# A change to a kernel

A Trainium2 kernel in raw Bass. Each change is traced through the code before it is run; then its result is given, and at the end why.

## The inputs

The reference program's inputs, by name, type and shape:

~~~text
L0_attn_x: float32 [4, 1024, 256]
L0_attn_miu_x: float32 [1, 1, 256]
L0_attn_lam: float32 [5, 1, 1, 256]
L0_attn_A: float32 [256, 160]
L0_attn_Bp: float32 [5, 32, 256]
L0_attn_td_miu: float32 [1, 1, 256]
L0_attn_tdA: float32 [256, 64]
L0_attn_tdB: float32 [64, 256]
L0_attn_u: float32 [4, 64]
L0_attn_Wk: float32 [256, 256]
L0_attn_Wv: float32 [256, 256]
L0_attn_Wr: float32 [256, 256]
L0_attn_Wo: float32 [256, 256]
L0_attn_Wg1: float32 [256, 160]
L0_attn_Wg2: float32 [160, 256]
L0_attn_gamma: float32 [256]
L0_attn_beta: float32 [256]
L0_ffn_Wr: float32 [256, 8]
L0_ffn_br: float32 [8]
L0_ffn_W1: float32 [8, 256, 512]
L0_ffn_b1: float32 [8, 512]
L0_ffn_W2: float32 [8, 512, 256]
L0_ffn_b2: float32 [8, 256]
~~~

## The kernel

This version passes the check below. Parts that the changes do not touch are left out, as marked.

~~~python
from contextlib import ExitStack
import numpy as np
import concourse.bass as bass
from concourse import mybir
F32 = mybir.dt.float32
F32R = mybir.dt.float32r
I32 = mybir.dt.int32
U32 = mybir.dt.uint32
ALU = mybir.AluOpType
ACT = mybir.ActivationFunctionType
AX = mybir.AxisListType
P = 128
NB, T, C = 4, 1024, 256
TOK = NB * T
CC = C // P
HEAD = 64
H2 = P // HEAD
NT = TOK // P
NCH = T // P
HID, E = 512, 8
HC = HID // P
LORA, NS = 32, 5
GR = NS * LORA
TDR = 64
# ... lines 25 to 27 left out
LEAF = 64
LEVELS = [0, 1, 2, 4, 8, 16, 32]
UB = NB // 2
UN = UB * P
# ... lines 32 to 36 left out
MX, TDM, UU, LAM = [CC * n for n in range(4)]
NVEC = LAM + CC * NS
IDN, TRI, ONE = 0, P, 2 * P
SPARE = 3 * P
LOW = SPARE + 1
NCONST = LOW + 1
# ... lines 43 to 48 left out
COLS = CC * UN
CHUNK_TOT = sum(COLS // B for B in (1, 2, 4, 8, 16, 32, 64))
# ... lines 51 to 55 left out
NJ = 2 * NB
NSEG, PITCH, SEG = NB * NS, (NB * (T + 1)) // (NB * NS), 28
SHIFT = [4 + (P * c - 4) % NS for c in range(NCH)]
BASE = [(P * c + NS - f) // NS for c, f in enumerate(SHIFT)]
GSEG = NS * SEG
TC5 = NS * GSEG
GAP = 172
PAD, TAIL = 4, 184
NXT = CC * NB * (T + 1)
CSN, CRN = 64, 32
def seq(u, c):
    return 2 * c + u
def other(u, c):
    return (1, c) if u == 0 else (0, c + 1)
def nth(u, c, n):
    return 5 * seq(u, c) + n + 1
def program(nc, io):
    with ExitStack() as ctx:
        def sb(name, shape, dt=F32):
            return ctx.enter_context(nc.sbuf_tensor(name, shape, dt))
        xnf = sb("xnT", [P, PAD + NXT + TAIL])
        w1 = sb("w1", [P, E * CC * HID])
        w2 = sb("w2", [P, E * HC * C])
        b1c = sb("b1c", [P, E * HC])
        bst = sb("bst", [P, NS, C], F32R)
        tdA = sb("tdA", [P, CC, TDR])
# ... lines 82 to 88 left out
        con = sb("con", [P, NCONST])
        msk = sb("msk", [P, len(LEVELS), LEAF], U32)
        brr = sb("brr", [P, E])
        S = sb("S", [P, 2, UB * CC, P])
# ... lines 93 to 100 left out
        expert = sb("expert", [1, FT], I32)
        small = sb("small", [P, 96])
# ... lines 103 to 110 stand in the diff
        tgx = sb("tgx", [P, 2, UN], F32R)
        tw = sb("tw", [UB * TDR, P])
# ... lines 113 to 128 left out
        G2 = ctx.enter_context(nc.psum_tensor("G2", [P, 1024], F32))
        F2 = ctx.enter_context(nc.psum_tensor("F2", [P, 1024], F32))
        YB = ctx.enter_context(nc.psum_tensor("YB", [P, 1024], F32))
        G = [G2[:, 0:512], G2[:, 512:1024]]
        FA, FB = F2[:, 0:512], F2[:, 512:1024]
# ... lines 134 to 136 left out
        Y, BB = YB[:, 0:512], YB[:, 512:1024]
        xn_d = nc.dram_tensor("xn_d", [1 + TOK, C], F32, kind="Internal").ap()
# ... lines 139 to 145 stand in the diff
            "ru lev a gr big spread "
            "kT kt y sq S_dec sm S_new gg va gv gy yg ym yb z zt zc om o st0 st1 "
            "xs0 xs1 b20 b21 bp fxt fx fw fhm fh fym fy ys0 ys1 "
            "out").split()}
        def cvec(col, cc):
            return vec[:, col + cc:col + cc + 1]
# ... lines 152 to 154 left out
            return a.rearrange("p c b n -> p (c b n)")
        def heads(a):
            return a.rearrange("p (g i) -> p g i", i=HEAD)
        def bcast(a, n):
            return a.rearrange("p (g o) -> p g o", o=1).broadcast_to([a.shape[0], a.shape[1], n])
        xnT = xnf[:, PAD:PAD + NXT].rearrange("p (c b t) -> p c b t", c=CC, b=NB)
        ident = con[:, IDN:IDN + P]
        tgh = con[:, TRI:TRI + UN]
        aT = AT[:, 0].rearrange("p h c b n -> p (h c b n)")
        aT1 = AT[:, 1].rearrange("p h c b n -> p (h c b n)")
        rout = aT1[:, 0:NROUTE]
# ... lines 166 to 171 left out
        HAT = FAT + 2 * TC5
        codes_f = [w1[:, FAT + TC5 * k:FAT + TC5 * (k + 1)] for k in range(2)]
# ... lines 174 to 181 stand in the diff
        xdr = io["x"].rearrange("(j t p) c -> j p t c", j=NJ, t=4)
        ores = io["out"][0:TOK, :].rearrange("(u b k p) c -> k u p b c", u=2, b=UB, k=NCH)
        xkr = xn_d[1:1 + TOK, :].rearrange("(j t p) c -> j p t c", j=NJ, t=4)
        def xrow(j, shift):
            return xnT[:, :, j // 2, 512 * (j % 2) + shift:512 * (j % 2) + shift + 512]
# ... lines 187 to 189 left out
                    small[:, 24 + 12 * h:32 + 12 * h].rearrange("p (t k) -> p t k", t=4),
                    small[:, 32 + 12 * h:36 + 12 * h], small[:, 88 + 4 * h:92 + 4 * h])
        def pair_of(j):
            return G if j % 2 == 0 else [FA, FB]
        def tokens_of(c, cc, shift):
            at = PAD + cc * NB * (T + 1) + BASE[c] + shift - 1
# ... lines 196 to 201 stand in the diff
        def home(c):
            return YB if c % 2 == 0 else F2
        def kept(c, t):
            own = cd_d[2 * LORA * c:2 * LORA * (c + 1), NS * P * t:NS * P * (t + 1)]
            return own.rearrange("(x r) n -> r x n", x=2)
        def xunit(u, c, shift):
            return xnT[:, :, UB * u:UB * (u + 1), c * P + shift:c * P + shift + P]
# ... lines 209 to 214 left out
        def totals(u, B):
            at = 0 if B == 1 else sum(COLS // b for b in (1, 2, 4, 8, 16, 32, 64) if b < B)
            return D[:, u, at:at + COLS // B]
        USE = {n: i for i, n in enumerate(("m0", "m1", "tw", "m2", "d", "k", "m3", "v", "m4", "r", "tg"))}
# ... lines 219 to 222 left out
        def tensor_program(pe):
            def ln_transpose(j):
                pe.wait_ge(s["xna"], j + 1)
                pe.wait_ge(s["xnd"], j + 1)
                if j == 0:
                    pe.wait_ge(s["cn"], 16)
                elif j > 1:
# ... lines 230 to 234 left out
            def ln_logits(j):
                pe.wait_ge(s["tc"], j + 1)
                if j == 0:
                    pe.wait_ge(s["c1"], 48)
                for cc in range(CC):
                    for t in range(4):
                        i1 = pe.matmul(LL[LORA * t:LORA * (t + 1), j * P:(j + 1) * P], wrt[:, cc, :], xrow(j, 1)[:, cc, t * P:(t + 1) * P],
                                       start=(cc == 0), stop=(cc == 1), tile_position=(0, LORA * t))
                i1.then_inc(s["lg"])
            def logits_back():
                pe.wait_ge(s["lgc"], 1)
# ... lines 246 to 255 stand in the diff
                    for cc in range(CC):
                        for t in range(NB):
                            i1 = pe.matmul(home(c)[LORA * t:LORA * (t + 1), g * GAP:g * GAP + GSEG], wA[:, cc, LORA * g:LORA * (g + 1)],
                                           xxb[c % 2][:, cc, t * GSEG:(t + 1) * GSEG], start=(cc == 0), stop=(cc == 1), tile_position=(0, LORA * t))
                i1.then_inc(s["hm"])
            def counts():
                oh = flat(res[:, 0, :, :])[:, 256:512]
                pe.wait_ge(s["step"], 5)
                pe.matmul(L[1][:, 0:NT * E], con[:, TRI:TRI + P], oh, start=True, stop=True)
                pe.matmul(L[1][:, NT * E:2 * NT * E], con[:, ONE:ONE + P], oh, start=True, stop=True).then_inc(s["cnt"])
            def table(g):
                pe.wait_ge(s["att"], 3)
                pe.wait_ge(s["ohp"], g + 1)
                for t in range(8 * g, 8 * g + 8):
                    i1 = pe.matmul(FA[:, 0:2 * FT], at_row[:, t, :], at_tile[:, t, :], start=(t == 0), stop=(t == NT - 1))
                if g == 3:
                    i1.then_inc(s["inv"])
# ... lines 273 to 279 stand in the diff
                        pe.wait_ge(s["bst"], 2)
                        pe.wait_ge(s["tc"], NJ)
                elif n == 1:
                    if q:
                        pe.wait_ge(s["tg"], q)
                elif n == 2:
                    pe.wait_ge(s["m"], nth(u, c, 1))
                elif n == 3:
# ... lines 288 to 291 left out
                for cc in range(CC):
                    i1 = pe.matmul(bk[:, cc * UN:(cc + 1) * UN], bst[:, n, cc * P:(cc + 1) * P], cd[:, u, n, :].bitcast(F32R), start=True, stop=True)
                i1.then_inc(s["mm"])
            def decay_down(u, c):
                q = seq(u, c)
                pe.wait_ge(s["x"], nth(u, c, 0))
                pe.wait_ge(s["m"], nth(u, c, 0))
                bk = bank(u, c, "tw")
                for cc in range(CC):
                    for b in range(UB):
                        i1 = pe.matmul(bk[TDR * b:TDR * (b + 1), 0:P], tdA[:, cc, :], mixed_in(u, c, 0, cc)[:, b * P:(b + 1) * P],
                                       start=(cc == 0), stop=(cc == 1), tile_position=(0, TDR * b))
                i1.then_inc(s["tA"])
            def decay_up(u, c):
# ... lines 306 to 308 left out
                for cc in range(CC):
                    for h in range(H2):
                        for b in range(UB):
                            rows, at = slice(TDR * b, TDR * (b + 1)), slice(HEAD * h, HEAD * (h + 1))
# ... lines 313 to 325 left out
            def value(u, c):
                q = seq(u, c)
                pe.wait_ge(s["x"], nth(u, c, 2))
                pe.wait_ge(s["k"], q + 1)
                bk = bank(u, c, "v")
                for b in range(UB):
                    for cc in range(CC):
                        i1 = pe.matmul(bk[:, b * C:(b + 1) * C], mixture(u, c, 2)[:, cc, b, :], wv[:, cc, :], start=(cc == 0), stop=(cc == 1))
                i1.then_inc(s["vm"])
            def receptance(u, c):
                q = seq(u, c)
                pe.wait_ge(s["x"], nth(u, c, 3))
                pe.wait_ge(s["v"], q + 1)
                project(u, c, "r", wr, 3).then_inc(s["rm"])
            def gate_down(u, c):
                q = seq(u, c)
                pe.wait_ge(s["x"], nth(u, c, 4))
                pe.wait_ge(s["m"], nth(u, c, 4))
                bk = bank(u, c, "tg")
                for k in range(2):
                    for cc in range(CC):
                        i1 = pe.matmul(bk[:, k * UN:(k + 1) * UN], wg1[:, cc, k * P:(k + 1) * P], mixed_in(u, c, 4, cc), start=(cc == 0), stop=(cc == 1))
                i1.then_inc(s["gm"])
            def first_levels(u, c):
# ... lines 350 to 354 left out
                for cc in range(CC):
                    for b in range(UB):
                        for k in range(P // LEAF):
                            at = slice(LEAF * k, LEAF * (k + 1))
                            for h in range(H2):
                                rows = slice(HEAD * h, HEAD * (h + 1))
# ... lines 361 to 363 left out
            def level(u, c, li):
# ... lines 365 to 367 left out
                B = LEVELS[li]
                for cc in range(CC):
                    for b in range(UB):
                        for k in range(P // LEAF):
                            at = slice(LEAF * k, LEAF * (k + 1))
                            for h in range(H2):
                                rows = slice(HEAD * h, HEAD * (h + 1))
# ... lines 375 to 378 left out
            def block(u, c):
# ... lines 380 to 382 left out
                for cc in range(CC):
                    for b in range(UB):
                        for h in range(H2):
                            rows = slice(HEAD * h, HEAD * (h + 1))
# ... lines 387 to 400 left out
            def read_out(u, c, b):
# ... lines 402 to 413 left out
                for cc in range(CC):
                    at = b * C + cc * P
# ... lines 416 to 478 left out
            def down(f):
                pe.wait_ge(s["fh"], f + 1)
                if f == 0:
                    pe.wait_ge(s["ew2"], 128)
# ... lines 483 to 485 left out
            def half(h):
# ... lines 487 to 515 left out
                receptance(u, c + 1)
# ... lines 517 to 527 left out
                gate_down(u, c + 1)
                block(*v)
# ... lines 530 to 576 stand in the diff
            table(0)
            level(0, 0, 6)
            receptance(1, 0)
# ... lines 580 to 582 left out
            gate_down(1, 0)
            for h in range(NU - 2):
                half(h)
            c = NCH - 1
# ... lines 587 to 615 left out
        def vector_program(dve):
            def moments(j):
# ... lines 618 to 623 left out
                if j > 1:
                    dve.wait_ge(s["xna"], j - 1)
# ... lines 626 to 629 left out
                dve.tensor_scalar(rs, mv[:, :, 1], EPS_LN, None, ALU.add).then_inc(s["ve"])
            def normalise(j):
                st, mv, rs, nm = moments_of(j)
                dve.wait_ge(s["rs"], j + 1)
                dve.scalar_tensor_tensor(nm, mv[:, :, 0], -1.0, rs, ALU.mult, ALU.mult).then_inc(s["nm"])
                for t in (2, 3):
# ... lines 636 to 647 stand in the diff
                    dve.wait_ge(s[f"ck{c % 3}"], CSN * (c // 3))
                dve.tensor_tensor(codes_hl[c % 3][:, 1, :, :].bitcast(F32R), own_columns(c), codes_hl[c % 3][:, 0, :, :], ALU.subtract).then_inc(s["lo"])
            def logits():
                dve.wait_ge(s["lgt"], 1)
                dve.wait_ge(s["c1"], 48)
# ... lines 653 to 658 stand in the diff
            def centred():
# ... lines 660 to 662 left out
                dve.tensor_reduce(mwv, wv3, AX.X, ALU.add).then_inc(s["cst"])
                dve.wait_ge(s["cst"], 1)
                dve.tensor_scalar(mwv, mwv, 1.0 / HEAD, None, ALU.mult).then_inc(s["cst"])
# ... lines 666 to 668 left out
                at = slice(2 * LORA, 4 * LORA)
                dve.tensor_tensor(wg2x[at, :], raw[at, :], wg2x[at, :].bitcast(F32), ALU.subtract).then_inc(s["gx"])
                dve.wait_ge(s["cst"], 2)
                dve.tensor_tensor(wv3, wv3, bcast(mwv, HEAD), ALU.subtract).then_inc(s["wvc"])
# ... lines 673 to 679 left out
            def step(n, i1):
                i1.then_inc(s["step"])
                dve.wait_ge(s["step"], n)
            def less_maximum():
                dve.wait_ge(s["ls"], 1)
                step(1, dve.tensor_reduce(m1, Lg, AX.X, ALU.max))
                dve.tensor_tensor(ex, Lg, bcast(m1, E), ALU.subtract).then_inc(s["step"])
            def probabilities():
                dve.wait_ge(s["exp"], 1)
                step(3, dve.tensor_reduce(m1, ex, AX.X, ALU.add))
                dve.reciprocal(m1, m1).then_inc(s["step"])
            def largest():
                dve.wait_ge(s["step"], 4)
                dve.tensor_tensor(ex, ex, bcast(m1, E), ALU.mult).then_inc(s["ve"])
                dve.wait_ge(s["ve"], NJ + 1)
                dve.tensor_reduce(prob[:, :], ex, AX.X, ALU.max).then_inc(s["ve"])
                dve.wait_ge(s["ve"], NJ + 2)
                dve.tensor_tensor(oh, ex, bcast(prob[:, :], E), ALU.is_equal).then_inc(s["ve"])
                dve.wait_ge(s["ve"], NJ + 3)
                dve.wait_ge(s["c2"], 80)
                dve.tensor_tensor(oh, oh, rank8, ALU.mult).then_inc(s["ve"])
                dve.wait_ge(s["ve"], NJ + 4)
                dve.tensor_reduce(m1, oh, AX.X, ALU.max).then_inc(s["ve"])
                dve.wait_ge(s["ve"], NJ + 5)
                dve.tensor_tensor(oh, rank8, bcast(m1, E), ALU.is_equal).then_inc(s["step"])
            def totals_of_tiles():
                dve.wait_ge(s["step"], 6)
                for e in range(E):
                    i1 = dve.tensor_tensor_scan(ex[:, :, e], tot[:, :, e], tot[:, :, e], 0.0, ALU.add, ALU.bypass)
                step(7, i1)
            def tiles_of_experts():
                cnt = ex[:, NT - 1, :]
                cmp = lgs.rearrange("p (e j) -> p e j", e=E)
                tile_at = rout[:, TILE_AT:TILE_AT + E * NT].rearrange("p (e j) -> p e j", e=E)
                step(8, dve.tensor_tensor(cmp, bcast(cnt, NT), tile_at, ALU.is_gt))
                step(9, dve.tensor_reduce(tl, cmp, AX.X, ALU.add))
                step(10, dve.tensor_tensor_scan(en, tl, tl, 0.0, ALU.add, ALU.bypass))
                step(11, dve.tensor_tensor(tl, en, tl, ALU.subtract))
                step(12, dve.tensor_scalar(tl, tl, float(P), None, ALU.mult))
            def places():
                step(13, dve.tensor_tensor(pre, pre, ex, ALU.add))
                step(14, dve.tensor_tensor(pre, pre, tot, ALU.subtract))
                step(15, dve.tensor_tensor(pre, pre, tl.rearrange("p (o e) -> p o e", o=1).broadcast_to([P, NT, E]), ALU.add))
            def slots():
                step(16, dve.tensor_tensor(pre, pre, oh, ALU.mult))
                step(17, dve.tensor_reduce(m1, pre, AX.X, ALU.add))
                dve.tensor_copy(slot[:, :], m1).then_inc(s["slot"])
            def places_of_tiles():
# ... lines 728 to 796 left out
            def level(u, c, li):
# ... lines 798 to 807 left out
                else:
                    B = LEVELS[li]
# ... lines 810 to 836 left out
            def decay_state(u, c):
# ... lines 838 to 841 left out
                for h in range(H2):
                    rows = slice(HEAD * h, HEAD * (h + 1))
# ... lines 844 to 847 left out
            def add_state(u, c):
# ... lines 849 to 851 left out
                for h in range(H2):
                    rows = slice(HEAD * h, HEAD * (h + 1))
# ... lines 854 to 874 left out
            def gated(u, c):
# ... lines 876 to 878 left out
                dve.tensor_tensor(flat(z), flat(yn), BB[:, :], ALU.mult).then_inc(s["z"])
            def gate_terms(u, c):
                dve.wait_ge(s["th"], seq(u, c) + 1)
                rest = tg[:, u, UN:2 * UN]
                dve.scalar_tensor_tensor(tgx[:, u, :], tgh, con[:, LOW:LOW + 1], rest, ALU.mult, ALU.add).then_inc(s["tx"])
            def expert_out(f):
# ... lines 885 to 888 left out
                dve.scalar_tensor_tensor(ys[:, f % 2, :], FB[:, 0:C], of_row[:, f, 1:2], b2t[:, f % 2, :], ALU.mult, ALU.add).then_inc(s["fy"])
# ... lines 890 to 926 left out
            dve.wait_ge(s["z_pool"], 1)
# ... lines 928 to 994 stand in the diff
            levels(0, 0, 5)
# ... lines 996 to 1001 stand in the diff
            grow(0, 0, 64, 6)
# ... lines 1003 to 1005 left out
            c = NCH - 1
            gate_terms(1, c)
# ... lines 1008 to 1026 left out
        def scalar_program(act):
            def normalise(j):
                st, mv, rs, nm = moments_of(j)
                act.wait_ge(s["nm"], j + 1)
                for t in range(2):
                    i1 = act.activation(xtok[:, 4 * j + t, :], xall[:, 4 * j + t, :], ACT.Identity, bias=nm[:, t:t + 1], scale=rs[:, t:t + 1])
                i1.then_inc(s["xna"])
            def columns(j):
                act.wait_ge(s["tr"], j + 1)
                for cc in range(CC):
# ... lines 1037 to 1050 stand in the diff
                    act.wait_ge(s["lo"], c - 1)
                act.activation(codes_f[c % 2].rearrange("p (t g) -> p t g", g=NS),
                               home(c)[:, 0:NS * GAP].rearrange("p (g t) -> p t g", g=NS)[:, 0:GSEG, :], ACT.Tanh).then_inc(s["h"])
                act.wait_ge(s["h"], c + 1)
                if c > 2:
                    act.wait_ge(s[f"ck{c % 3}"], CSN * (c // 3))
                act.activation(codes_hl[c % 3][:, 0, :, :].bitcast(F32R), own_columns(c), ACT.Copy).then_inc(s["hi"])
# ... lines 1058 to 1066 stand in the diff
                    i1 = act.activation(flat(res[:, 1, :, :])[:, 256 * n:256 * (n + 1)], L[1][:, 256 * n:256 * (n + 1)], ACT.Copy)
                i1.then_inc(s["step"])
            def exponentials():
                ex = flat(res[:, 0, :, :])[:, 0:256]
                act.wait_ge(s["step"], 2)
                act.activation(ex, ex, ACT.Exp).then_inc(s["exp"])
            def decay_down(u, c):
                q = seq(u, c)
                act.wait_ge(s["tA"], q + 1)
                if q:
                    act.wait_ge(s["tB"], q)
                act.activation(tw[:, :], bank(u, c, "tw")[:, 0:P], ACT.Tanh).then_inc(s["tw"])
            def decay(u, c):
                q = seq(u, c)
                act.wait_ge(s["tB"], q + 1)
                if q > 1:
                    act.wait_ge(s["gr"], NGROW * (q - 2) + 1)
                for cc in range(CC):
                    i1 = act.activation(D[:, u, cc * UN:(cc + 1) * UN].rearrange("p (b n) -> p b n", b=UB), both(u, c)[:, :, cc * P:(cc + 1) * P],
                                        ACT.Exp, bias=cvec(TDM, cc))
                i1.then_inc(s["d"])
            def value(u, c):
                q = seq(u, c)
                act.wait_ge(s["vm"], q + 1)
                if q > 1:
                    act.wait_ge(s["sm"], q - 1)
                act.activation(flat(V[:, u, :, :]), bank(u, c, "v")[:, :], ACT.Copy).then_inc(s["v"])
            def receptance(u, c):
                q = seq(u, c)
                act.wait_ge(s["rm"], q + 1)
                if q > 1:
                    act.wait_ge(s["y"], q - 1)
                act.activation(flat4(R[:, u]), bank(u, c, "r")[:, :], ACT.Copy).then_inc(s["r"])
            def gate_down(u, c):
# ... lines 1101 to 1104 left out
                act.activation(tg[:, u, :], bank(u, c, "tg")[:, :], ACT.Tanh).then_inc(s["tg"])
# ... lines 1106 to 1108 left out
                act.activation(tgh.bitcast(F32R), tg[:, u, UN:2 * UN], ACT.Copy).then_inc(s["th"])
            def bonus(u, c):
                q = seq(u, c)
                act.wait_ge(s["r"], q + 1)
                if q:
                    act.wait_ge(s["lev"], NPAIR * (q - 1) + 1)
                for cc in range(CC):
                    act.activation(Ru[:, cc, :, :, 0:LEAF], R[:, u, cc, :, :].rearrange("p b (k n) -> p b k n", n=LEAF), ACT.Copy, scale=cvec(UU, cc))
                act.activation(Ru[:, :, :, :, LEAF:WIDE].rearrange("p c b k n -> p (c b k) n"),
                               flat4(R[:, u]).rearrange("p (g n o) -> p g n o", n=LEAF // 2, o=2)[:, :, :, 1], ACT.Copy).then_inc(s["ru"])
# ... lines 1119 to 1124 left out
            def spread(u, c):
                act.wait_ge(s["a"], NLEV * (seq(u, c) + 1))
                for k in range(P // LEAF):
                    at = slice(LEAF * k, LEAF * (k + 1))
# ... lines 1129 to 1164 left out
            def weights(f):
# ... lines 1166 to 1171 left out
                act.activation(w1s[:, :, :, :].rearrange("p c k n -> p (c k n)"), w1[:, bass.ds(n * (CC * HID), CC * HID)], ACT.Copy).then_inc(s["fw"])
# ... lines 1173 to 1179 left out
            def half(h):
# ... lines 1181 to 1207 left out
                bonus(u, c + 1)
# ... lines 1209 to 1211 left out
                gate_down(u, c + 1)
# ... lines 1213 to 1220 left out
            act.dma_start(con[:, :], io["con"]).then_inc(s["cn"], 16)
            for dst, src in ((wrt, io["Wr"].rearrange("(c p) n -> p c n", p=P)),
                             (wA, io["A"].rearrange("(c p) n -> p c n", p=P)), (brr[:, :], io["br"].partition_broadcast(P))):
                act.dma_start(dst, src).then_inc(s["c1"], 16)
# ... lines 1225 to 1265 stand in the diff
            block(0, 0)
            spread(0, 0)
            gate_down(1, 0)
            for h in range(NU - 2):
                half(h)
            c = NCH - 1
# ... lines 1272 to 1294 left out
        def gpsimd_program(pool):
            def inverse_deviation(j):
                rs = moments_of(j)[2]
                pool.wait_ge(s["ve"], j + 1)
                pool.tensor_tensor(rs, rs, mhalf[:, 0:1].broadcast_to([P, 4]), ALU.pow).then_inc(s["rs"])
            def difference(u, c):
                q = seq(u, c)
# ... lines 1302 to 1307 stand in the diff
                pool.wait_ge(s["gv"], seq(u, c) + 1)
                pool.tensor_tensor(gy, gv, mhalf[:, 0:1].broadcast_to([P, UB * GROUPS]), ALU.pow).then_inc(s["gy"])
            def tokens(f):
                if f == 0:
                    pool.wait_ge(s["srow"], 1)
                    pool.wait_ge(s["xk"], 16 * (NJ + 1))
# ... lines 1314 to 1316 left out
            landed = [("out", 16 * (NCH + 1))]
            def after_last_sum(name, count):
                pool.wait_ge(s[landed[-1][0]], landed[-1][1])
                landed.append((name, count))
            def expert_rows(f):
# ... lines 1322 to 1325 left out
                pool.indirect_dma_start(io["out"], bass.IndirectOffsetOnAxis(dst_row[:, f:f + 1], 0), ys[:, f % 2, :], None,
                                        compute_op=ALU.add).then_inc(s[f"ys{f % 2}"], 16)
            def attention_rows(u, c):
                pool.wait_ge(s["o"], seq(u, c) + 1)
                after_last_sum(f"st{u}", 16 * (c + 1))
                pool.dma_start(ores[c, u, :, :, :], res[:, u, :, :], accum_op=ALU.add).then_inc(s[f"st{u}"], 16)
            def half(h):
# ... lines 1333 to 1348 left out
                if c + 1 + u < NCH:
# ... lines 1350 to 1352 left out
                    tokens(1)
                if fc is not None:
                    expert_rows(fc)
            pool.memset(mhalf, -0.5)
            pool.memset(xnf[:, 0:PAD], 0.0)
            pool.memset(xnf[:, PAD + NXT:PAD + NXT + 4], 0.0)
            pool.memset(xnT[:, :, :, 0:1], 0.0).then_inc(s["z_pool"])
            pool.memset(hsT[:, :, :], 0.0).then_inc(s["z_pool"])
            pool.wait_ge(s["z_pool"], 2)
            pool.memset(S[:, :, :, :], 0.0)
            pool.memset(AP_[:, :, :, :, :], 0.0).then_inc(s["z_pool"])
            pool.memset(aT, 0.0).then_inc(s["z_pool"])
            for j in range(NJ):
# ... lines 1366 to 1374 left out
            c = NCH - 1
# ... lines 1376 to 1386 left out
        def sync_program(sp):
            def load(j):
                sp.dma_start(xall[:, 4 * j:4 * j + 4, :], xdr[j, :, :, :]).then_inc(s[f"x{j}"], 16)
            def keep_codes(c):
                sp.wait_ge(s["hi"], c + 1)
                sp.wait_ge(s["lo"], c + 1)
                for t in range(NB):
                    sp.dma_start(kept(c, t), codes_hl[c % 3][LORA * t:LORA * (t + 1), :, :, :].rearrange("p x i n -> p x (i n)")).then_inc(s[f"ck{c % 3}"], 16)
            def codes(u, c):
                q = seq(u, c)
                if c:
                    sp.wait_ge(s["mm"], nth(u, c - 1, 4))
                src = cd_d[2 * LORA * c:2 * LORA * (c + 1), :].rearrange("r (s b n) -> r s b n", s=NS, b=NB)
                for k in range(2):
                    sp.dma_start(cd[2 * LORA * k:2 * LORA * (k + 1), u, :, :].rearrange("r s (b n) -> r s b n", b=UB),
                                 src[:, :, UB * u:UB * (u + 1), :]).then_inc(s[f"cr{u}"], 16)
# ... lines 1403 to 1416 left out
            for q in range(4):
                sp.dma_start(braw[LORA * q:LORA * (q + 1), :, :], io["Bp"].rearrange("s r c -> r s c")).then_inc(s["c2"], 16)
            sp.dma_start(rout, io["rout"]).then_inc(s["c2"], 16)
# ... lines 1420 to 1432 left out
            for j in range(NJ):
                sp.wait_ge(s["xna"], j + 1)
                sp.wait_ge(s["xnd"], j + 1)
# ... lines 1436 to 1442 stand in the diff
            sp.wait_ge(s["ck1"], CSN)
            codes(0, 1)
            for k in range(3):
                sp.wait_ge(s[f"ck{k}"], CSN * ((NCH + 2 - k) // 3))
            sp.dma_start(b1c[:, :], io["b1c"]).then_inc(s["ew1"], 16)
            for e in range(E):
                sp.dma_start(w1[:, e * CC * HID:(e + 1) * CC * HID].rearrange("p (c n) -> p c n", c=CC),
                             io["W1"][e].rearrange("(c p) n -> p c n", p=P)).then_inc(s["ew1"], 16)
            for k in range(NCH):
                at = slice(NB * P * k, NB * P * (k + 1))
                sp.dma_start(io["out"][at, :], io["x"][at, :]).then_inc(s["out"], 16)
# ... lines 1454 to 1457 left out
            for e in range(E):
                sp.dma_start(w2[:, e * HC * C:(e + 1) * HC * C].rearrange("p (c n) -> p c n", c=HC),
                             io["W2"][e].rearrange("(c p) n -> p c n", p=P)).then_inc(s["ew2"], 16)
# ... lines 1461 to 1464 left out
            sp.wait_ge(s["out"], 16 * (NCH + 1))
            sp.wait_ge(s["st0"], 16 * NCH)
            sp.wait_ge(s["st1"], 16 * NCH)
# ... lines 1468 to 1474 left out
def constants():
    con = np.zeros((P, NCONST), np.float32)
# ... lines 1477 to 1490 left out
    for n, B in enumerate(LEVELS):
        at = (s == t) if B == 0 else (s // (2 * B) == t // (2 * B)) & (s % (2 * B) < B) & (t % (2 * B) >= B)
        msk[:, n, 0:LEAF if B == 0 else LEAF // 2] = at if B == 0 else at.reshape(P, -1, 2, B)[:, :, 1].reshape(P, LEAF // 2)
    return con, rout, msk
def kernel(**inp):
# ... lines 1496 to 1498 left out
    con, rout, msk = constants()
    col = lambda v: v.reshape(-1, CC, P).transpose(2, 0, 1).reshape(P, -1)
    vec = np.concatenate([col(g[n]) for n in ("a_miu_x", "a_td_miu", "a_u", "a_lam")], axis=1)
    four = lambda w, axis: np.concatenate([w] + 3 * [np.take(w, range(P, GR), axis)], axis)
# ... lines 1503 to 1518 left out
~~~

## The check

Each version is built for the chip and then run in the instruction-level simulator with its race detector on. The run must end, and the outputs must be finite and agree with the reference within bounds. A version can fail by a data race, a semaphore race, a deadlock, NaN or inf, wrong values, a read of memory that it has not written, or a refusal by the build. The simulator fills memory that was never written with NaN and refuses most reads of bytes that still belong to an earlier tile.

## Change 1, to the kernel above

~~~diff
--- before.py
+++ after.py
@@ -103,8 +103,8 @@
         cd = sb("cd", [P, 2, NS, UN])
         mix = sb("mix", [P, 3, CC, UB, P])
         ba = sb("ba", [P, CC, UB, P])
-        R = sb("R", [P, 2, CC, UB, P])
-        K = sb("K", [P, 2, CC, UB, P])
+        RK = sb("RK", [P, 4 * COLS])
+        R, K = (RK[:, 2 * COLS * k:2 * COLS * (k + 1)].rearrange("p (u c b n) -> p u c b n", u=2, c=CC, b=UB) for k in range(2))
         D = sb("D", [P, 2, 2 * CC * UN])
         V = sb("V", [P, 2, UB, C])
         tg = sb("tg", [P, 2, 2 * UN])
@@ -139,7 +139,7 @@
         cd_d = nc.dram_tensor("cd_d", [NCH * 2 * LORA, NSEG * P], F32, kind="Internal").ap()
         s = {n: ctx.enter_context(nc.semaphore("s_" + n)) for n in (
             "cv cn c1 c2 w x0 x1 x2 x3 x4 x5 x6 x7 xk ck0 ck1 ck2 z_pool omx bn ag ve rs nm xna xnd tr tc sc lg xx hm h hi lo "
-            "ls lgc lgt bst cst wvc ew1 ew2 "
+            "four hg hf hc cx ls lgc lgt bst cst wvc ew1 ew2 "
             "step exp cnt slot att ohp inv back srow drow ex "
             "cr0 cr1 "
             "ba mm m x tA tw tB d km k vm v rm r gm tg th tx gx "
@@ -174,8 +174,9 @@
         codes_hl = [w1[:, HAT + 2 * NS * P * k:HAT + 2 * NS * P * (k + 1)].rearrange("p (x i n) -> p x i n", x=2, i=NS) for k in range(3)]
         lgs = w1s[:, 0, :, :].rearrange("p k n -> p (k n)")[:, 0:NT * E]
         wA = flat(z)[:, 0:CC * GR].rearrange("p (c n) -> p c n", c=CC)
+        wA4 = D[:, :, :].rearrange("p u n -> p (u n)")[:, 0:CC * GR * 4].rearrange("p (a m) -> p a m", m=P)
         wrt = w1s[:, 1, 0, 0:CC * LORA].rearrange("p (c n) -> p c n", c=CC)
-        lgT = D[:, 1, :]
+        lgT = V[:, :, :, :].rearrange("p u b c -> p (u b c)")
         braw = mix[:, :, :, :, :].rearrange("p s c b n -> p (s c b n)")[:, 0:NS * C].rearrange("p (s n) -> p s n", s=NS)
         mhalf = small[:, 59:60]
         omx = small[:, 56:58]
@@ -196,6 +197,25 @@
             return xnf[:, at:at + NB * (T + 1)].rearrange("p (s n) -> p s n", n=PITCH)[:, :, 0:SEG]
         def codes_in(c, cc):
             return xxb[c % 2][:, cc, :].rearrange("p (s n) -> p s n", n=SEG)
+        def half_of(strips, u):
+            return strips.rearrange("p (s b) n -> p s b n", b=NB)[:, :, UB * u:UB * (u + 1), :]
+        def first_strips():
+            found = []
+            for b in range(UB):
+                at = [GSEG * (UB * s + b) + SHIFT[0] - (b - s) % NS for s in range(NS)]
+                s = 0
+                while s < NS:
+                    n = 1
+                    while s + n < NS and at[s + n] - at[s + n - 1] == (at[s + 1] - at[s]):
+                        n += 1
+                    found.append((b, at[s], at[s + 1] - at[s] if n > 1 else P, s, n))
+                    s += n
+            return found
+        def first_codes_of(at, step, n):
+            return RK[:, at:at + step * n].rearrange("p (s n) -> p s n", n=step)[:, :, 0:P]
+        def first_rows(b, s, n):
+            return cd[:, 0, s:s + n, P * b:P * (b + 1)]
+        FIRST_HOMES = [Y, BB, G[0], G[1], FA]
         def own_columns(c):
             at = FAT + TC5 * (c % 2) + SHIFT[c]
             return w1[:, at:at + NS * (GSEG - 1)].rearrange("p (i n) -> p i n", i=NS)[:, :, 0:P]
@@ -246,10 +266,24 @@
                 for j in range(NJ):
                     i1 = pe.transpose(LL[:, j * P:(j + 1) * P], lgT[:, j * P:(j + 1) * P], ident)
                 i1.then_inc(s["lgt"])
+            def first_codes():
+                pe.wait_ge(s["xx"], 1)
+                pe.wait_ge(s["four"], 1)
+                for g in range(NS):
+                    if g == 2:
+                        pe.wait_ge(s["tc"], NJ - 1)
+                    elif g == 4:
+                        pe.wait_ge(s["tc"], NJ)
+                    for cc in range(CC):
+                        i1 = pe.matmul(FIRST_HOMES[g][:, 0:UB * GSEG], wA4[:, NS * cc + g, :], half_of(codes_in(0, cc), 0).rearrange("p s b n -> p s (b n)"),
+                                       start=(cc == 0), stop=(cc == 1))
+                    i1.then_inc(s["hg"])
             def codes(c):
-                pe.wait_ge(s["xx"], c + 1)
+                pe.wait_ge(s["xx"], c + 2)
                 if c == 0:
-                    pe.wait_ge(s["c1"], 48)
+                    pe.wait_ge(s["hf"], 2)
+                elif c == 1:
+                    pe.wait_ge(s["hf"], NS)
                 elif c > 1:
                     pe.wait_ge(s["h"], c - 1)
                 for g in range(NS):
@@ -273,7 +307,12 @@
             def mixed(u, c, n):
                 q = seq(u, c)
                 if n == 0:
-                    pe.wait_ge(s[f"cr{u}"], CRN * (c + 1))
+                    if u:
+                        pe.wait_ge(s["cr1"], CRN * (c + 1))
+                    elif c:
+                        pe.wait_ge(s["cr0"], CRN * c)
+                    else:
+                        pe.wait_ge(s["cx"], len(first_strips()))
                     if q:
                         pe.wait_ge(s["r"], q)
                     else:
@@ -530,47 +569,48 @@
                 output(u, c)
                 if fc is not None:
                     down(fc)
-            for j in range(NJ + 1):
-                if j < NJ:
-                    ln_transpose(j)
+            for j in range(NJ):
+                ln_transpose(j)
                 if j:
                     ln_logits(j - 1)
+            first_codes()
+            ln_logits(NJ - 1)
             codes(0)
-            codes(1)
             logits_back()
-            codes(2)
-            codes(3)
-            codes(4)
-            pe.wait_ge(s["w"], 208)
             mixed(0, 0, 0)
             mixed(0, 0, 1)
+            codes(1)
+            pe.wait_ge(s["w"], 208)
             decay_down(0, 0)
             mixed(0, 0, 2)
             decay_up(0, 0)
+            codes(2)
+            counts()
             key(0, 0)
-            codes(5)
-            counts()
             mixed(0, 0, 3)
             pe.wait_ge(s["wvc"], 1)
             value(0, 0)
-            codes(6)
+            codes(3)
             mixed(0, 0, 4)
             receptance(0, 0)
+            codes(4)
             pe.wait_ge(s["ls"], 1)
             pe.wait_ge(s["step"], 6)
             first_levels(0, 0)
-            codes(7)
             mixed(1, 0, 0)
             gate_down(0, 0)
             mixed(1, 0, 1)
+            codes(5)
             level(0, 0, 2)
             decay_down(1, 0)
             mixed(1, 0, 2)
+            codes(6)
             level(0, 0, 3)
             decay_up(1, 0)
             level(0, 0, 4)
             key(1, 0)
             mixed(1, 0, 3)
+            codes(7)
             level(0, 0, 5)
             value(1, 0)
             mixed(1, 0, 4)
@@ -636,12 +676,22 @@
                     i1 = dve.tensor_scalar(xtok[:, 4 * j + t, :], xall[:, 4 * j + t, :], mv[:, t, 0:1], rs[:, t:t + 1], ALU.subtract, ALU.mult)
                 i1.then_inc(s["xnd"])
             def shifted(c):
-                if c == 0:
-                    dve.wait_ge(s["tc"], NJ)
-                for cc in range(CC):
-                    dve.wait_ge(s["sc"], CC * c + cc + 1)
+                for cc in range(CC):
+                    dve.wait_ge(s["sc"], CC * (c + 1) + cc + 1)
                     i1 = dve.scalar_tensor_tensor(codes_in(c, cc), tokens_of(c, cc, 0), cvec(MX, cc), codes_in(c, cc), ALU.mult, ALU.add)
                 i1.then_inc(s["xx"])
+            def shifted_half(u):
+                for cc in range(CC):
+                    dve.wait_ge(s["sc"], CC * u + cc + 1)
+                    for b in range(UB):
+                        own = half_of(codes_in(0, cc), u)[:, :, b, :]
+                        i1 = dve.scalar_tensor_tensor(own, half_of(tokens_of(0, cc, 0), u)[:, :, b, :], cvec(MX, cc), own, ALU.mult, ALU.add)
+                i1.then_inc(s["xx"])
+            def first_low():
+                for k, (b, at, step, s0, n) in enumerate(first_strips()):
+                    dve.wait_ge(s["hc"], k + 1)
+                    rows = first_rows(b, s0, n)
+                    dve.scalar_tensor_tensor(rows.bitcast(F32R), rows, con[:, LOW:LOW + 1], first_codes_of(at, step, n), ALU.mult, ALU.add).then_inc(s["cx"])
             def low_codes(c):
                 dve.wait_ge(s["hi"], c + 1)
                 if c > 2:
@@ -653,6 +703,8 @@
                 dve.tensor_tensor(Lg, LL[:, :].rearrange("p (t e) -> p t e", e=LORA)[:, :, 0:E],
                                   brr[:, :].rearrange("p (o e) -> p o e", o=1).broadcast_to([P, NT, E]), ALU.add).then_inc(s["ls"])
             def weights():
+                dve.wait_ge(s["c2"], 80)
+                dve.tensor_copy(bst[:, :, :], braw).then_inc(s["bst"])
                 dve.wait_ge(s["bst"], 1)
                 at = slice(2 * LORA, 4 * LORA)
                 dve.tensor_tensor(bst[at, :, :], braw[at, :, :], bst[at, :, :].bitcast(F32), ALU.subtract).then_inc(s["bst"])
@@ -928,67 +980,64 @@
             dve.wait_ge(s["cv"], 16)
             dve.tensor_scalar(omx, vec[:, MX:MX + CC], -1.0, 1.0, ALU.mult, ALU.add).then_inc(s["omx"])
             moments(0)
-            normalise(0)
             moments(1)
-            for j in range(1, NJ):
-                if j == 1:
-                    normalise(1)
-                if j + 1 < NJ:
-                    moments(j + 1)
-                if j > 1:
-                    normalise(j)
-            shifted(0)
-            shifted(1)
-            low_codes(0)
-            shifted(2)
-            logits()
-            less_maximum()
-            low_codes(1)
-            shifted(3)
+            for j in range(NJ):
+                normalise(j)
+                if j + 2 < NJ:
+                    moments(j + 2)
+            shifted_half(0)
             weights()
-            low_codes(2)
-            shifted(4)
-            probabilities()
-            low_codes(3)
-            centred()
+            shifted_half(1)
+            first_low()
             mixed(0, 0, 0)
             added(0, 0, 0)
             mixed(0, 0, 1)
             added(0, 0, 1)
-            low_codes(4)
+            shifted(1)
+            low_codes(0)
             mixed(0, 0, 2)
             added(0, 0, 2)
-            shifted(5)
-            largest()
+            logits()
+            less_maximum()
+            centred()
+            shifted(2)
             key(0, 0)
-            low_codes(5)
             mixed(0, 0, 3)
             added(0, 0, 3)
-            shifted(6)
-            totals_of_tiles()
-            tiles_of_experts()
+            low_codes(1)
+            probabilities()
+            shifted(3)
             mixed(0, 0, 4)
             added(0, 0, 4)
-            low_codes(6)
-            shifted(7)
-            places()
-            slots()
+            largest()
+            low_codes(2)
+            shifted(4)
             dve.wait_ge(s["z_pool"], 3)
             levels(0, 0, 0, 1)
-            low_codes(7)
+            low_codes(3)
+            totals_of_tiles()
             mixed(1, 0, 0)
             added(1, 0, 0)
+            shifted(5)
+            gate_terms(0, 0)
             levels(0, 0, 2)
-            gate_terms(0, 0)
+            low_codes(4)
+            tiles_of_experts()
             mixed(1, 0, 1)
             added(1, 0, 1)
+            shifted(6)
+            places()
             levels(0, 0, 3)
+            slots()
             mixed(1, 0, 2)
-            places_of_tiles()
+            low_codes(5)
             added(1, 0, 2)
             levels(0, 0, 4)
+            shifted(7)
             key(1, 0)
+            low_codes(6)
             mixed(1, 0, 3)
+            places_of_tiles()
             added(1, 0, 3)
             experts_of_tiles()
             at_rows(0)
@@ -996,6 +1045,7 @@
             at_rows(1)
             mixed(1, 0, 4)
             added(1, 0, 4)
+            low_codes(7)
             at_rows(2)
             levels(0, 0, 6)
             at_rows(3)
@@ -1037,14 +1087,30 @@
                     i1 = act.activation(xrow(j, 1)[:, cc, :], pair_of(j)[cc][:, :], ACT.Copy)
                 i1.then_inc(s["tc"])
             def scaled(c):
-                if c == 0:
-                    act.wait_ge(s["tc"], NJ)
-                    act.wait_ge(s["xna"], NJ)
+                if c > 1:
+                    act.wait_ge(s["hm"], c - 1)
+                else:
                     act.wait_ge(s["xnd"], NJ)
-                elif c > 1:
-                    act.wait_ge(s["hm"], c - 1)
                 for cc in range(CC):
                     act.activation(codes_in(c, cc), tokens_of(c, cc, 1), ACT.Copy, scale=omx[:, cc:cc + 1]).then_inc(s["sc"])
+            def scaled_half(u):
+                act.wait_ge(s["tc"], NJ - 1 + u)
+                act.wait_ge(s["xna"], NJ - 1)
+                act.wait_ge(s["xnd"], NJ - 1)
+                for cc in range(CC):
+                    act.activation(half_of(codes_in(0, cc), u), half_of(tokens_of(0, cc, 1), u), ACT.Copy, scale=omx[:, cc:cc + 1]).then_inc(s["sc"])
+            def four_copies():
+                act.wait_ge(s["c1"], 48)
+                act.activation(wA4.rearrange("p a (o n) -> p a o n", n=LORA),
+                               wA.rearrange("p c (g o n) -> p (c g) o n", g=NS, o=1).broadcast_to([P, CC * NS, 4, LORA]), ACT.Copy).then_inc(s["four"])
+            def first_codes():
+                codes_of = RK[:, 0:NS * UB * GSEG].rearrange("p (s t g) -> p s t g", s=NS, g=NS)
+                for g in range(NS):
+                    act.wait_ge(s["hg"], g + 1)
+                    act.activation(codes_of[:, :, :, g], FIRST_HOMES[g][:, 0:UB * GSEG].rearrange("p (s t) -> p s t", s=NS), ACT.Tanh).then_inc(s["hf"])
+                act.wait_ge(s["hf"], NS)
+                for b, at, step, s0, n in first_strips():
+                    act.activation(first_rows(b, s0, n).bitcast(F32R), first_codes_of(at, step, n), ACT.Copy).then_inc(s["hc"])
             def codes(c):
                 act.wait_ge(s["hm"], c + 1)
                 if c > 1:
@@ -1058,9 +1124,6 @@
             def logits_kept():
                 act.wait_ge(s["lg"], NJ)
                 act.activation(lgT, LL[:, :], ACT.Copy).then_inc(s["lgc"])
-            def weights_of_codes():
-                act.wait_ge(s["c2"], 80)
-                act.activation(bst[:, :, :], braw, ACT.Copy).then_inc(s["bst"])
             def counted():
                 act.wait_ge(s["cnt"], 1)
                 for n in range(2):
@@ -1225,41 +1288,44 @@
             act.wait_ge(s["z_pool"], 1)
             act.activation(small[:, 60:61], mhalf, ACT.Identity)
             act.wait_ge(s["omx"], 1)
-            for j in range(NJ + 1):
-                if j < NJ:
-                    normalise(j)
+            for j in range(NJ):
+                normalise(j)
                 if j:
                     columns(j - 1)
-            scaled(0)
-            scaled(1)
+                else:
+                    four_copies()
+            scaled_half(0)
+            columns(NJ - 1)
+            scaled_half(1)
+            first_codes()
             logits_kept()
             codes(0)
+            scaled(1)
+            act.wait_ge(s["w"], 208)
+            decay_down(0, 0)
+            codes(1)
             scaled(2)
-            codes(1)
+            decay(0, 0)
+            exponentials()
+            codes(2)
             scaled(3)
-            weights_of_codes()
-            codes(2)
+            value(0, 0)
+            receptance(0, 0)
+            bonus(0, 0)
+            codes(3)
             scaled(4)
-            exponentials()
-            codes(3)
+            counted()
             codes(4)
             scaled(5)
-            act.wait_ge(s["w"], 208)
-            decay_down(0, 0)
-            decay(0, 0)
+            gate_down(0, 0)
+            decay_down(1, 0)
             codes(5)
             scaled(6)
+            decay(1, 0)
+            codes(6)
             scaled(7)
-            counted()
-            value(0, 0)
-            codes(6)
-            receptance(0, 0)
-            bonus(0, 0)
+            value(1, 0)
             codes(7)
-            gate_down(0, 0)
-            decay_down(1, 0)
-            decay(1, 0)
-            value(1, 0)
             receptance(1, 0)
             bonus(1, 0)
             act.wait_ge(s["z_pool"], 4)
@@ -1302,6 +1368,10 @@
                 if q:
                     pool.wait_ge(s["m"], 5 * q)
                 else:
+                    pool.wait_ge(s["tc"], 3)
+                if q == 1:
+                    pool.wait_ge(s["tc"], NJ - 1)
+                elif c == NCH // 2:
                     pool.wait_ge(s["tc"], NJ)
                 pool.tensor_tensor(ba[:, :, :, :], xunit(u, c, 0), xunit(u, c, 1), ALU.subtract).then_inc(s["ba"])
             def deviation(u, c):
@@ -1436,7 +1506,6 @@
                 sp.dma_start(xkr[j, :, :, :], xtok[:, 4 * j:4 * j + 4, :]).then_inc(s["xk"], 16)
             keep_codes(0)
             sp.wait_ge(s["ck0"], CSN)
-            codes(0, 0)
             codes(1, 0)
             for c in range(1, NCH):
                 keep_codes(c)
~~~

### Trace

1. Hunks in order.
 - Buffers: R and K become views of one RK of 4*COLS = 2048 columns.
 - Semaphores: four, hg, hf, hc, cx are added.
 - wA4 is laid over D (1280 of its 2048 columns); lgT moves from D[:, 1] to V (1024 columns).
 - Helpers: half_of, first_strips, first_codes_of, first_rows, FIRST_HOMES.
 - TensorE: first_codes is new, codes(c) waits on xx at c+2, and mixed n=0 waits on cx or a shifted cr0.
 - TensorE order: codes(1..7) and counts() move among the unit work.
 - VectorE: shifted_half, first_low, bst copy in weights(), and a reordered prologue.
 - ScalarE: scaled_half, four_copies, first_codes, reordered prologue.
 - GpSimd: `tc` waits in difference. Sync: codes(0, 0) is removed.

2. RK. 2*COLS = 1024 = 2*2*2*128, so each view has the old shape. The first codes fill columns 0 to 5*2*140 = 1400. R is next written by ScalarE receptance(0, 0), after `rm`. That matmul stands behind PE mixed(0, 0, 0), which waits `s["cx"]` at 4, so the first_low reads are over. Closed by that wait.

3. wA4. The copy writes [128, 10, 4, 32] with a = 5*cc + g, and PE reads `wA4[:, NS * cc + g, :]`. The writer waits c1 at 48 and PE waits four at 1. D's next printed writer, decay(0, 0), waits tB, from PE work issued after first_codes. The skill's TensorE page states that matmuls start and complete in program order, so the reads are finished.

4. lgT in V. logits_kept writes it, and PE waits lgc before transposing. The next writer is ScalarE value(0, 0) after `vm`, a later PE matmul. Closed.

5. Do the first strips come from finished tiles? Strips are j = 4s+b, with 5 strips of pitch 205 per batch. For u=0 the last is j=17: batch 3, columns 410 to 437, tile 6. `act.wait_ge(s["tc"], NJ - 1 + u)` gives 7, hence tiles 0 to 6. For u=1, j=18 starts at column 615 of batch 3, tile 7, and the wait is 8. VectorE reads shift 0 after sc, which carries the same order. Where xxb lies is left out, so whether the weaker xna/xnd waits suit it is not decided.

6. first_strips by hand.
 - b=0: at = 5, 281, 562, 843, 1124, giving (5, step 276, 2 strips) and (562, step 281, 3 strips).
 - b=1: 144, 425, 701, 982, 1263, giving (144, 281, 2) and (701, 281, 3).
 - There are four entries, so hc and cx reach 4.
 - The largest slice ends at 1544, inside 2048; the last column read is 1263+127 = 1390, inside the 1400 written.
 - Within a strip of 140 columns the offsets equal those of the old SHIFT + 139i with i = (b-s)%5.
 The value of con[:, LOW] is left out; gate_terms uses it in the same hi/lo form.

7. PSUM homes. Each first matmul writes 280 columns, one bank. G[0] and G[1] held tile 6, and `tc` at 7 frees them; FA held tile 7, and `tc` at 8 frees it. codes(0) overwrites YB after hf at 2, codes(1) overwrites F2 after hf at 5. One operand is open: `half_of(...).rearrange("p s b n -> p (s b n)")` has steps 112, 28, 1 with counts 5, 2, 28, so s does not fold into b. How the builder treats that grouping is not shown, so no finding is based on it.

8. Counts. The two halves give xx = 2 and sc = 4, so codes(c) at c+2 and shifted(c) at CC*(c+1)+cc+1 agree. cr0 now first rises for codes(0, 1), and `CRN * c` is 32 at c=1. In difference, q=0 uses tiles 0 and 2 (tc 3), q=1 uses tiles 4 and 6 (tc 7), and c=4 waits for 8. The bst copy follows c2 at 80, with its own wait at 1. All agree.

9. The new PE order, from logits_back: mixed(0,0,0), mixed(0,0,1), codes(1), decay_down, mixed(0,0,2), decay_up, codes(2), counts(), key(0,0), mixed(0,0,3), value. Can counts() pass at that place? It begins `pe.wait_ge(s["step"], 5)`.
 - Increments of step: step(1) and the subtract in less_maximum give 2; step(3) and the reciprocal in probabilities give 4.
 - The final is_equal in largest() gives 5. ScalarE counted() adds the sixth, only after cnt, which counts() itself raises.
 So 5 requires VectorE to finish largest().

10. The new VectorE order: first_low, mixed and added for n = 0 and 1, shifted(1), low_codes(0), mixed and added for n = 2, logits, less_maximum, centred, shifted(2), key(0,0), mixed(0,0,3), added, low_codes(1), probabilities, shifted(3), mixed(0,0,4), added, largest. Thus largest() stands after VectorE key(0,0), mixed(0,0,3) and mixed(0,0,4). Those consume PE key(0,0), mixed(0,0,3) and mixed(0,0,4), all issued on PE after counts().

11. Could VectorE run past key and mixed without the PE results? Their bodies are left out. PE side shows the handshake: mixed ends `i1.then_inc(s["mm"])`, value waits `s["k"]`, and PE n=2 waits `s["m"]` at nth(u, c, 1). A consumer that did not wait for mm or km would read a product not yet computed. The old order fits the handshake: VectorE ran largest() before key(0,0), and PE ran counts() after key(0,0). The change reversed both.

12. Does everything reach that point? PE codes(2) needs xx at 4, from shifted(2), which stands before VectorE key. scaled(2) needs hm at 1 and follows ScalarE codes(1). decay(0,0) needs only tB, and exponentials needs step 2, from less_maximum. So PE gets to counts() with step at most 2, ScalarE goes on to value(0,0) and waits on vm, and VectorE waits in key(0,0). PE cannot issue key(0,0) past its own blocked wait. The cycle is counts → largest → key/mixed on VectorE → key/mixed on PE → counts.

13. Remaining order. counts() reads con TRI and ONE before any gate_down writes tgh there. Sync keep_codes only follows hi and lo, and no other engine increments step, so nothing breaks the cycle.

14. Weighing: the addressing, counts and aliases that can be checked hold. The cycle in steps 9 to 12 does not depend on timing and is met in the prologue. The unresolved grouping in step 7 is the only rival and rests on unseen builder behaviour. The forecast is a deadlock, with TensorE waiting for step 5 in counts() and VectorE waiting for key(0,0).

Verdict before the run: it deadlocks (chance of passing: 4 in 100).

### Result

The version failed with a data race.

~~~text
RaceCondition: Single-core race (core 0)
READ(xnT) without proper synchronization with prior op WRITE(xnT) which is Activation instruction #40, but this READ is only synchronized with Activation instructions through #39.
Prior Instruction I-8551 : ACT Activation wait:S[s_tr]>=8 out=[dt.float32@xnT_set+3592:[[8388, 128], [1, 512]]] in=[dt.float32@F2_set:[[1024, 128], [1, 512]], 0, 1, 0] func=ActivationFunctionType.Copy 
Current Instruction I-6346 : DVE TensorScalarPtr wait:S[s_sc]>=2 out=[dt.float32@w1_set+560:[[8192, 128], [112, 5], [1, 28]]] in=[dt.float32@xnT_set+4103:[[8388, 128], [820, 5], [1, 28]], dt.float32@vec_set+1:[[16, 128], [1, 1]], dt.float32@w1_set+560:[[8192, 128], [112, 5], [1, 28]]] op0=AluOpType.mult reverse0=False op1=AluOpType.add reverse1=False apply_transpose=False is_tensor_scalar_addr=False is_scalar_tensor_tensor=True is_tensor_tensor_scan=False negate_second_output=False 
~~~

## Trying a fix

The ACT line, waiting `s_tr` at 8, is `columns(7)` for cc = 0: it writes 3592 to 4103. The DVE line, waiting `s_sc` at 2, is `shifted_half(0)` for cc = 1, b = 0. `tokens_of(0, 1, 0)` starts at 4 + 4100 + 0 + 0 - 1 = 4103, that last element. `scaled_half(0)` waits `tc` only at 7 and reads from 4104, so `sc` does not cover it. The new `shifted_half` and its dropped `tc` wait set this off. The cc = 1 pass must wait for `tc` at 8; cc = 0 keeps its early start, and u = 1 is already covered. The race hid the cycle of steps 9 to 12: `counts()` must follow TensorE's `mixed(0, 0, 4)` and precede the wait for `step` at 6. Moving it leaves VectorE's order alone.

~~~diff
--- before.py
+++ after.py
@@ -586,5 +586,4 @@
             decay_up(0, 0)
             codes(2)
-            counts()
             key(0, 0)
             mixed(0, 0, 3)
@@ -594,4 +593,5 @@
             mixed(0, 0, 4)
             receptance(0, 0)
+            counts()
             codes(4)
             pe.wait_ge(s["ls"], 1)
@@ -684,4 +684,6 @@
                 for cc in range(CC):
                     dve.wait_ge(s["sc"], CC * u + cc + 1)
+                    if cc:
+                        dve.wait_ge(s["tc"], NJ)
                     for b in range(UB):
                         own = half_of(codes_in(0, cc), u)[:, :, b, :]
~~~

With `tc` at 8 every `columns` write precedes the cc = 1 read, and ScalarE reaches `columns(7)` without needing `xx`. `counts()` now has all TensorE work that VectorE needs before `largest()` behind it, still ahead of ScalarE's `counted()` and of the gate writes over TRI. The printed order of `codes(4)` to `codes(7)` closes no other cycle. Left-out bodies, bank choices and aliases could still hide a fault, which is the remaining risk. Chance of passing: 80 in 100.

The patched version failed with a data race.

~~~text
PsumBankConflict: PSUM bank conflict (core 0): PE WRITE(F2) and the earlier Activation READ(F2) both use PSUM bank 2, partitions 0-31, and nothing orders them: the earlier instruction is Activation instruction #99 and engine PE is only synchronized with Activation instructions through #97. Two engines may not access one 2048-byte PSUM bank within the same 32-partition quadrant at the same time, reads included and whether or not their bytes overlap (here partitions 0-127 on Activation and 0-127 on PE): the bank is one single-ported RAM per partition and the hardware does not arbitrate. On trn2 the NEFF runs to completion and NRT reports TRAINIUM_NC_ERROR_TYPE_PSUM_COLLISION (NRT_EXEC_COMPLETED_WITH_ERR, code 1004), a colliding read can return corrupted data and a colliding Activation or DVE write is mostly dropped; measured for every pairing of a PE write, an Activation read or write and a DVE read or write in one block, clean across quadrants and across banks. Order the two with a semaphore wait, or put them on different banks. (neuron-cc's scheduler fences such pairs, in a pass conc
~~~

### A second try, on top of the first

The first fault is gone, and one it hid now shows; neither the first race nor a deadlock is reported. The message is cut at its end and names ACT #99 only by number. Counting the printed ScalarE calls from #40, `columns(7)`, with `scaled(7)` ending at #97 and `value(1, 0)` at #98, makes #99 likely the Tanh of `codes(7)`. It reads `home(7)`, which is F2. The PE write is likely `table(0)`, into `FA`, the first half of F2. It waits `att` and `ohp`, not `h`. Before the change VectorE ran `low_codes(7)`, which waits `hi` at 8, ahead of `at_rows(0)`, so those counts covered the read. The change put `low_codes(7)` after `at_rows(1)`. `table(0)` must itself wait for `h` at NCH; that leaves VectorE's new order alone.

~~~diff
--- before.py
+++ after.py
@@ -299,4 +299,6 @@
                 pe.matmul(L[1][:, NT * E:2 * NT * E], con[:, ONE:ONE + P], oh, start=True, stop=True).then_inc(s["cnt"])
             def table(g):
+                if g == 0:
+                    pe.wait_ge(s["h"], NCH)
                 pe.wait_ge(s["att"], 3)
                 pe.wait_ge(s["ohp"], g + 1)
~~~

`h` rises once per `codes(c)`, so 8 means that every Tanh has left F2 and YB. ScalarE's `codes(7)` needs TensorE's `codes(7)` and `value(1, 0)`, both issued before `table(0)`, and `lo` at 6, which VectorE reaches before `at_rows(0)`; no cycle is seen. The main risk is another alias in left-out lines that relied on the early `low_codes(7)`, or a wrong identification of #99. Chance of passing: 77 in 100.

The patched version passed the check.

The run bears out the wait on `h`; the count to #99 crosses left-out lines of `gate_down`, and the cut message does not name the PE write, so that it is `table(0)` is inferred. The move of `counts()` was never tested alone, so the cycle is not proven. The patched version was not run on a chip. The wait on `tc` quiets a report about an element whose result is not kept, as shown below, and gives up an overlap: the first `xx`, and with it TensorE's `first_codes()`, now waits for the last tile.

## Why change 1 failed

The rule of the first race is that a wait on increments of compute instructions covers only those instructions and what they are themselves ordered after: earlier compute work of the signalling engine and what that engine had waited for. `scaled_half(0)` raises `sc` ahead of `columns(NJ - 1)`. In the passing kernel the removed `dve.wait_ge(s["tc"], NJ)` in `shifted(0)` protected the read, and so did `sc`, because `scaled(0)` waited for `tc` at NJ first.

By the code this pair would not harm a chip's output. The raced element feeds only the first column of strip 0, whose codes land in RK columns 0 to 4. That strip's kept codes start at 5, and so does `own_columns(0)`.

The second race has its own rule, which the Trainium skill's page "PSUM — Partial Sum Buffer" states: two engines may not access one bank in one 32-partition quadrant at once, reads included. A write that reuses a bank must therefore be ordered, directly or through other engines, after the other engines' earlier accesses to it. `table(0)` likely had that order through VectorE's sequence, which the change altered; the bodies that raise `att` and `ohp` are left out.

On a chip. Only the checker objects to the first race; by the code and the pages no harm to the result on a chip follows from it (not run).

The trace in hindsight. Step 5 went wrong. It checked the far end of the last strip, then said "VectorE reads shift 0 after sc, which carries the same order". That assumed shift 0 touches only the tiles read at shift 1. Evaluating `at` for `cc` = 1 as well as `cc` = 0 would have shown the halo column inside tile 7's write.

Steps 9 to 12 name a further fault that no run reached. The printed order supports it, so a hang there is likely but not shown; the patched version does not have it, since `counts()` now follows `receptance(0, 0)`.

Step 7 freed the banks for the first codes and for `codes(0)` and `codes(1)`, but did not follow F2 on to its next user after the late `codes(7)`, which is `table(0)`. Step 14 left only the grouping of step 7 as a rival, so both races were missed.

To carry over. When a full wait is narrowed to the tiles a half needs, compute the first and last element of every shifted read for each channel block, because a halo column can fall in the preceding block's last tile. When work is moved later, look also for a PSUM bank whose next writer relied on the old order.
